# A change to a kernel

A Trainium2 kernel in Tile for eight cores. Each change is traced through the code before it is run; then its result is given, and at the end why.

## The inputs

From the reference program:

~~~python
kernel_name = 'mk_xattn_seq_d1_seqx_r2_03d48e'
~~~

The reference program's inputs, by name, type and shape, before any split over the cores:

~~~text
x: bfloat16 [4, 1024, 1024]
ctx_2048: bfloat16 [4, 1601, 1024]
mask_Bx1xSxS2_ff0: bfloat16 [4, 1, 1024, 1601]
L0_xattn_Wq: bfloat16 [1024, 1024]
L0_xattn_bq: bfloat16 [1024]
L0_xattn_Wk: bfloat16 [1024, 256]
L0_xattn_bk: bfloat16 [256]
L0_xattn_Wv: bfloat16 [1024, 256]
L0_xattn_bv: bfloat16 [256]
L0_xattn_Wo: bfloat16 [1024, 1024]
L0_xattn_bo: bfloat16 [1024]
L0_xattn_gamma: bfloat16 [1024]
L0_xattn_beta: bfloat16 [1024]
~~~

## The kernel

This version passes the check below.

~~~python
from contextlib import ExitStack
from concourse import bass, mybir
from concourse.libnrt import PhysicalAddress, logical_to_physical_core_id
from concourse.kernels.custom_comms.mesh import tile_mesh_allgather_device
from concourse.masks import make_identity
from concourse.replica_groups import get_dma_mask_from_physical
F32 = mybir.dt.float32
BF16 = mybir.dt.bfloat16
AF = mybir.ActivationFunctionType
ALU = mybir.AluOpType
P = 128
S = 1601
NS = 13
H = 1024
LB = 4
EPS = 1e-6
NARMS = 128
PB = 22
PB2 = 17
SCALE = 32 ** -0.5
RZ_LO, RZ_HI = 1e-30, 1e20
MASK_OFF, MASK_LO, MASK_HI = -300.0, -60.0, 20.0
def input_shard_spec():
    return {
        "x": (("core_a", "core_b"), "hbm", None),
        "ctx_2048": (("core_a", "core_b"), None, None),
        "mask_Bx1xSxS2_ff0": (("core_a", "core_b"), None, "hbm", None),
    }
def rows(s):
    return min(P, S - s * P)
def kernel(tc, ins, outs):
    nc = tc.nc
    x = ins["x"][0]
    ctx = ins["ctx_2048"][0]
    mask = ins["mask_Bx1xSxS2_ff0"][0, 0]
    wq, wk, wv, wo = (ins["L0_xattn_W" + c] for c in "qkvo")
    bq, bk, bv, bo = (ins["L0_xattn_b" + c] for c in "qkvo")
    gamma, beta = ins["L0_xattn_gamma"], ins["L0_xattn_beta"]
    out = outs[0]
    outer = ExitStack()
    es = ExitStack()
    with outer:
        const = outer.enter_context(tc.sbuf_pool(name="const", bufs=1))
        late = outer.enter_context(ExitStack())
        ec = es.enter_context
        outer.push(es)
        two = ec(tc.sbuf_pool(name="two", bufs=2))
        four = ec(tc.sbuf_pool(name="four", bufs=4))
        pp = ec(tc.sbuf_pool(name="pp", bufs=PB))
        ps_s = ec(tc.psum_pool(name="ps_s", bufs=3))
        ps_m = ec(tc.psum_pool(name="ps_m", bufs=1))
        x_sb = const.tile([P, LB, H], BF16, name="x_sb")
        wqp = const.tile([P, 2, 8, 4, P], BF16, name="wqp")
        wk_sb = const.tile([P, 8, 256], BF16, name="wk_sb")
        wv_sb = const.tile([P, 8, 256], BF16, name="wv_sb")
        brow = const.tile([10, P], BF16, name="brow")
        bvb = const.tile([P, 256], BF16, name="bvb")
        ctxT = const.tile([P, 8, NS * P], BF16, name="ctxT")
        KT = const.tile([P, 2, NS * P], BF16, name="KT")
        V = const.tile([P, NS + 1, 8, 34], BF16, name="V")
        vlast = const.tile([16, 2, 16, 34], BF16, name="vlast")
        klast = const.tile([P, 2, 64], BF16, name="klast")
        kpat = const.tile([P, 68], BF16, name="kpat")
        biasc = const.tile([P, 10], F32, name="biasc")
        mhalf = const.tile([P, 1], F32, name="mhalf")
        epst = const.tile([P, 1], F32, name="epst")
        rzall = const.tile([P, LB, 32], F32, name="rzall")
        mok = const.tile([P, 2, LB, 2], F32, name="mok")
        mcnt = const.tile([P, 3, LB, 2], F32, name="mcnt")
        ones = const.tile([P, 1], BF16, name="ones")
        okm = const.tile([P, 2 * LB * 32 + 4 * LB], F32, name="okm")
        flags = const.tile([1, 8, 16], F32, name="flags")
        ident = const.tile([P, P], BF16, name="ident")
        blocks = [(i * P, P) for i in range(LB)]
        NB = len(blocks)
        recv = [nc.dram_tensor(f"recv{i}", [8, n, H], BF16) for i, (_, n) in enumerate(blocks)]
        cc = ec(tc.collective(replica_groups=[list(range(8))], shared_outs=[r[:] for r in recv] + [flags[:]], sems=NB + 7))
        ec(tc.manual_schedule())
        early = ExitStack()
        outer.push(early)
        pp2 = early.enter_context(tc.sbuf_pool(name="pp2", bufs=PB2, side="right"))
        ps2 = ExitStack()
        outer.push(ps2)
        ps_x = [ps2.enter_context(tc.psum_pool(name="ps_x", bufs=1))]
        x_r = x.rearrange("(b p) h -> p b h", p=P)
        wq_r = wq[:, :].rearrange("(k p) n -> p k n", p=P)
        wk_r = wk[:, :].rearrange("(k p) n -> p k n", p=P)
        wv_r = wv[:, :].rearrange("(k p) n -> p k n", p=P)
        wo_r = wo[:, :].rearrange("(k p) n -> p k n", p=P)
        ld = nc.sync.dma_start
        ctx_nat = {}
        mask_nat = {}
        wq_st = {}
        def load_ctx(s):
            t = pp2.tile([P, H], BF16, name="q")
            ctx_nat[s] = t
            n = rows(s)
            ld(out=t[:n, :], in_=ctx[s * P : s * P + n, :])
        def load_mask(lb):
            t = two.tile([P, S], BF16, name="maskn")
            mask_nat[lb] = t
            ld(out=t[:], in_=mask[lb * P : (lb + 1) * P, :])
        def load_x(lb):
            ld(out=x_sb[:, lb, :], in_=x_r[:, lb, :])
        def load_wq(c, i):
            t = pp2.tile([P, H], BF16, name="q")
            wq_st[c, i] = t
            ld(out=t[:].rearrange("p (k n) -> p k n", k=2), in_=wq_r[:, 2 * i : 2 * i + 2, c * 512 : c * 512 + 512])
        def perm_wq(c, k, op):
            op(wqp[:, c, k].rearrange("p g (j d) -> p g j d", j=4), wq_st[c, k // 2][:, (k % 2) * 512 : (k % 2) * 512 + 512].rearrange("p (j g d) -> p g j d", j=4, g=4))
        ld(out=brow[0:4, :].rearrange("g (j d) -> g j d", j=4), in_=bq[0:512].rearrange("(j g d) -> g j d", j=4, g=4))
        ld(out=brow[4:8, :].rearrange("g (j d) -> g j d", j=4), in_=bq[512:1024].rearrange("(j g d) -> g j d", j=4, g=4))
        ld(out=brow[8:10, :], in_=bk[:].rearrange("(c n) -> c n", c=2))
        load_ctx(0)
        ld(out=wk_sb[:], in_=wk_r)
        load_x(0)
        for i in range(4):
            load_wq(0, i)
        load_ctx(1)
        load_mask(0)
        load_ctx(2)
        load_ctx(3)
        load_ctx(4)
        ld(out=bvb[:], in_=bv[None, :].to_broadcast([P, 256]))
        ld(out=wv_sb[:], in_=wv_r)
        for s in range(5, 9):
            load_ctx(s)
        load_x(1)
        for i in range(4):
            load_wq(1, i)
        warm = const.tile([P, 512], BF16, name="warm")[:]
        nc.vector.memset(warm, 0.0)
        make_identity(nc, ident[:])
        nc.vector.memset(V[:, :, :, 32:33], 1.0)
        nc.vector.memset(mhalf[:], -0.5)
        nc.vector.memset(ones[:], 1.0)
        nc.vector.memset(epst[:], EPS)
        nc.gpsimd.memset(kpat[:], 0.0)
        for j in range(4):
            nc.gpsimd.memset(kpat[32 * j : 32 * j + 32, :].rearrange("p (g w) -> p g w", w=17)[:, :, 4 * j : 4 * j + 1], 1.0)
        for c in range(2):
            nc.gpsimd.tensor_copy(vlast[:, c, :, 32:33], ident[:16, :16, None])
        xT = {}
        QT = {}
        emT = {}
        onat = {}
        flip = [0]
        now = [-1]
        def misc(shape, dt):
            flip[0] ^= 1
            pool = ps_x[0] if ps_x and flip[0] else ps_m
            return pool.tile(shape, dt, name="m")
        def chunks(n, cost, fn):
            return [(cost, lambda i=i: fn(i)) for i in range(n)]
        def warmup(n):
            t = ps_s.tile([P, 2, 512], F32, name="s")
            for i in range(n):
                nc.tensor.matmul(t[:, i % 2, :], warm[:, 0:P], warm, start=True, stop=True)
        def bias_item():
            t = misc([P, 10], BF16)
            nc.tensor.transpose(t[:], brow[:], ident[:10, :10])
            nc.vector.tensor_copy(biasc[:], t[:])
        def xt_item(lb, op=nc.vector.tensor_copy):
            def f(i):
                t = misc([P, 8, P], BF16)
                for k in range(8):
                    nc.tensor.transpose(t[:, k, :], x_sb[:, lb, k * P : (k + 1) * P], ident[:])
                xT[lb] = four.tile([P, 8, P], BF16, name="xT")
                op(xT[lb][:], t[:])
            return chunks(1, 1024, f)
        def ct_item(s, op=nc.vector.tensor_copy):
            def f(i):
                n = rows(s)
                t = misc([P, 8, P], BF16)
                src = ctx_nat.pop(s)
                for k in range(8):
                    nc.tensor.transpose(t[:, k, :n], src[:n, k * P : (k + 1) * P], ident[:n, :n])
                op(ctxT[:, :, s * P : s * P + n], t[:, :, :n])
            return chunks(1, 1024, f)
        def q_item(lb, c):
            st = {}
            def f(i):
                if i == 0:
                    st["t"] = misc([P, 4, P], F32)
                t = st["t"]
                for k in (2 * i, 2 * i + 1):
                    for g in range(4):
                        nc.tensor.matmul(t[:, g, :], wqp[:, c, k, g, :], xT[lb][:, k, :], start=(g == 0 and k == 0), stop=(g == 3 and k == 7))
                if i == 3:
                    q = two.tile([P, 4, P], BF16, name="QT", bufs=3)
                    QT[lb, c] = q
                    nc.vector.tensor_tensor(q[:], t[:], biasc[:, 4 * c : 4 * c + 4, None].to_broadcast([P, 4, P]), ALU.add)
            return chunks(4, 1024, f)
        def qg_item(lb, c, g):
            def f(i):
                t = misc([P, P], F32)
                for k in range(8):
                    nc.tensor.matmul(t[:], wqp[:, c, k, g, :], xT[lb][:, k, :], start=k == 0, stop=k == 7)
                if g == 0:
                    QT[lb, c] = two.tile([P, 4, P], BF16, name="QT", bufs=3)
                nc.vector.tensor_scalar(QT[lb, c][:, g, :], t[:], biasc[:, 4 * c + g : 4 * c + g + 1], None, ALU.add)
            return chunks(1, 1024, f)
        def k_item(ss, c):
            st = {}
            def f(i):
                if i == 0:
                    st["t"] = misc([P, 4, P], F32)
                t = st["t"]
                s = ss[i]
                n = rows(s)
                for k in range(8):
                    nc.tensor.matmul(t[:, i, :n], wk_sb[:, k, c * P : (c + 1) * P], ctxT[:, k, s * P : s * P + n], start=(i == 0 and k == 0), stop=(i == len(ss) - 1 and k == 7))
                if i == len(ss) - 1:
                    w = sum(rows(a) for a in ss)
                    nc.vector.tensor_scalar(KT[:, c, ss[0] * P : ss[0] * P + w], t[:].rearrange("p a b -> p (a b)")[:, 0:w], biasc[:, 8 + c : 9 + c], None, ALU.add)
                    if ss[-1] == NS - 1:
                        nc.vector.tensor_tensor(klast[:, c, :], kpat[:, 0:64], KT[:, c, S - 1 : S].to_broadcast([P, 64]), ALU.mult)
            return chunks(len(ss), 1024, f)
        v_done = {}
        def v_item(ss, c):
            st = {}
            def f(i):
                if i == 0:
                    st["t"] = misc([P, 4, P], F32)
                t = st["t"]
                s = ss[i]
                n = rows(s)
                for k in range(8):
                    nc.tensor.matmul(t[:n, i, :], ctxT[:, k, s * P : s * P + n], wv_sb[:, k, c * P : (c + 1) * P], start=(i == 0 and k == 0), stop=(i == len(ss) - 1 and k == 7))
                if i == len(ss) - 1:
                    m = len(ss)
                    nc.vector.tensor_tensor(
                        V[:n, ss[0] : ss[0] + m, 4 * c : 4 * c + 4, 0:32],
                        t[:n, 0:m, :].rearrange("p a (h d) -> p a h d", h=4),
                        bvb[:n, None, c * P : (c + 1) * P].to_broadcast([n, m, P]).rearrange("p a (h d) -> p a h d", h=4),
                        ALU.add,
                    )
                    v_done.update({(x, c): now[0] for x in ss if x != NS - 1})
            return chunks(len(ss), 1024, f)
        def vtail_item(c):
            def f(i):
                t = misc([P, 2, P], F32)
                c0 = c * P
                for k in range(8):
                    nc.tensor.matmul(t[64:128, 0, 0:64], ctxT[:, k, S - 65 : S - 1], wv_sb[:, k, c0 + 64 : c0 + 128], start=k == 0, stop=k == 7)
                for k in range(8):
                    nc.tensor.matmul(t[:16, 1, :], ctxT[:, k, S - 1 : S].to_broadcast([P, 16]), wv_sb[:, k, c0 : c0 + P], start=k == 0, stop=k == 7)
                nc.vector.tensor_tensor(
                    V[64:128, NS, 4 * c + 2 : 4 * c + 4, 0:32],
                    t[64:128, 0, 0:64].rearrange("p (h d) -> p h d", h=2),
                    bvb[64:128, c0 + 64 : c0 + 128].rearrange("p (h d) -> p h d", h=2),
                    ALU.add,
                )
                row = two.tile([16, P], BF16, name="vrow", bufs=1)
                nc.vector.tensor_tensor(row[:], t[:16, 1, :], bvb[:16, c0 : c0 + P], ALU.add)
                nc.vector.tensor_tensor(
                    vlast[:, c, :, 0:32].rearrange("p (j g) d -> p j g d", g=4),
                    row[:].rearrange("p (j d) -> p j d", j=4)[:, :, None, :].to_broadcast([16, 4, 4, 32]),
                    ident[:16, :16].rearrange("p (j g) -> p j g", g=4)[:, :, :, None].to_broadcast([16, 4, 4, 32]),
                    ALU.mult,
                )
                v_done[NS - 1, c] = now[0]
            return chunks(1, 1536, f)
        def m_item(lb, half):
            def f(i):
                if half == 0:
                    emT[lb] = four.tile([P, NS + 1, P], BF16, name="emT")
                t = misc([P, 8, P], BF16)
                mk = mask_nat[lb]
                for i in range(8 if half == 0 else 4):
                    s0 = (8 * half + i) * P
                    nc.tensor.transpose(t[:, i, :], mk[:, s0 : s0 + P], ident[:])
                if half == 1:
                    nc.tensor.transpose(t[0:64, 4, :], mk[:, S - 65 : S - 1], ident[:])
                    nc.tensor.transpose(t[64:128, 4, :], mk[:, S - 65 : S - 1], ident[:])
                    nc.tensor.transpose(t[:, 5, :], mk[:, S - 1 : S].to_broadcast([P, P]), ident[:])
                n = 8 if half == 0 else 6
                nc.scalar.activation(emT[lb][:, 8 * half : 8 * half + n, :], t[:, 0:n, :], AF.Exp)
            return chunks(1, 1024 if half == 0 else 896, f)
        def mask_range(lb, i):
            hf, kind = divmod(i, 3)
            m = mask_nat[lb][:, hf * 801 : min(S, hf * 801 + 801)]
            d = two.tile([P, 801], BF16, name="mscr", bufs=1)[:, 0 : min(801, S - hf * 801)]
            acc = mcnt[:, kind, lb, hf : hf + 1]
            if kind == 0:
                nc.vector.tensor_scalar(d, m, MASK_LO, 0.0, ALU.is_lt, ALU.add, accum_out=acc)
            elif kind == 1:
                nc.vector.tensor_scalar(d, m, MASK_OFF, 0.0, ALU.is_le, ALU.add, accum_out=acc)
            else:
                nc.vector.tensor_scalar(d, m, MASK_HI, 0.0, ALU.is_gt, ALU.add, accum_out=acc)
        def mask_ok():
            nc.vector.tensor_tensor(mok[:, 0], mcnt[:, 0], mcnt[:, 1], ALU.is_equal)
            nc.vector.tensor_scalar(mok[:, 1], mcnt[:, 2], 0.0, None, ALU.is_equal)
        phases = [(lb, c) for c in range(2) for lb in range(LB)]
        steps = [(ph, s) for ph in range(8) for s in range(NS)]
        NT = len(steps)
        first = [ph * NS for ph in range(8)]
        s_ps = {}
        p_sb = {}
        def scores(t, fill=0):
            ph, s = steps[t]
            lb, c = phases[ph]
            n = rows(s)
            tl = [ps_s.tile([P, 2, 512], F32, name="s") for _ in range(2)]
            for _ in range(fill):
                nc.tensor.matmul(tl[0][:, 0, :], ident[:], warm, start=True, stop=True)
            if s == NS - 1:
                for j in range(4):
                    r = slice(32 * j, 32 * j + 32)
                    o = slice(64 * (j // 2), 64 * (j // 2) + 64)
                    nc.tensor.matmul(tl[0][o, j % 2, :], KT[r, c, S - 65 : S - 1], QT[lb, c][r].rearrange("p g l -> p (g l)"), start=True, stop=True)
                for g in range(4):
                    nc.tensor.matmul(tl[1][:16, 0, 0:P], klast[:, c, 16 * g : 16 * g + 16], QT[lb, c][:, g, :], start=g == 0, stop=g == 3)
                s_ps[t] = tl
                return
            for j in range(4):
                r = slice(32 * j, 32 * j + 32)
                nc.tensor.matmul(tl[j // 2][:n, j % 2, :], KT[r, c, s * P : s * P + n], QT[lb, c][r].rearrange("p g l -> p (g l)"), start=True, stop=True)
            s_ps[t] = tl
        def expo(t, h):
            ph, s = steps[t]
            n = rows(s)
            pool = pp2 if (t < NS and h == 1) else pp
            p = pool.tile([P, 8, P], BF16, name="q" if pool is pp2 else "p")
            p_sb[t, h] = p
            if s == NS - 1:
                if h == 0:
                    nc.scalar.activation(p[:].rearrange("p a l -> p (a l)"), s_ps[t][0][:].rearrange("p a l -> p (a l)"), AF.Exp, scale=SCALE)
                else:
                    nc.scalar.activation(p[:16, 0, :], s_ps[t][1][:16, 0, 0:P], AF.Exp, scale=SCALE)
                return
            nc.scalar.activation(p[:n].rearrange("p a l -> p (a l)"), s_ps[t][h][:n].rearrange("p a l -> p (a l)"), AF.Exp, scale=SCALE)
        def on_pool(t, h):
            return h == 1 and t < NT - 6 and steps[t][1] != NS - 1 and (t < 13 or t % 2 == 1)
        def mult(t, h):
            ph, s = steps[t]
            lb = phases[ph][0]
            n = rows(s)
            p = p_sb[t, h]
            eng = nc.gpsimd if on_pool(t, h) else nc.vector
            if s == NS - 1:
                if h == 0:
                    eng.tensor_tensor(p[:], p[:], emT[lb][:, s, None, :].to_broadcast([P, 8, P]), ALU.mult)
                else:
                    eng.tensor_tensor(p[:16, 0, :], p[:16, 0, :], emT[lb][:16, NS, :], ALU.mult)
                return
            eng.tensor_tensor(p[:n], p[:n], emT[lb][:n, s, None, :].to_broadcast([n, 8, P]), ALU.mult)
        av_ps = {}
        av_done = {}
        def av_chunk(ph, h, t):
            lb, c = phases[ph]
            s = steps[t][1]
            n = rows(s)
            if s == 0:
                pool = ps_m if (ph, h) == (7, 1) else av_pool[0]
                av_ps[ph, h] = pool.tile([P, 8, 33], F32, name="m")
            a = av_ps[ph, h]
            if s == NS - 1:
                p = p_sb[t, 0]
                q = p_sb[t, 1]
                if h == 1:
                    p_sb.pop((t, 0))
                    p_sb.pop((t, 1))
                o = slice(64 * h, 64 * h + 64)
                for i in range(8):
                    nc.tensor.matmul(a[:, i, :], p[o, i, :], V[o, s + h, 4 * c + 2 * h + i // 4, 0:33], start=False, stop=False)
                nc.tensor.matmul(a[:], q[:16, 0, :], vlast[:, c, 8 * h : 8 * h + 8, 0:33], start=False, stop=True)
            else:
                p = p_sb.pop((t, h))
                for i in range(8):
                    nc.tensor.matmul(a[:, i, :], p[:n, i, :], V[:n, s, 4 * c + 2 * h + i // 4, 0:33], start=(s == 0 and i == 0), stop=False)
            if s == NS - 1:
                if lb not in onat:
                    onat[lb] = four.tile([P, 32, 32], BF16, name="onat")
                h0 = 16 * c + 8 * h
                rz = rzall[:, lb, h0 : h0 + 8, None]
                nc.vector.reciprocal(rz, a[:, :, 32:33])
                nc.vector.tensor_tensor(onat[lb][:, h0 : h0 + 8, :], a[:, :, 0:32], rz.to_broadcast([P, 8, 32]), ALU.mult)
                av_done[ph, h] = now[0]
        oT = {}
        yt = {}
        stt = {}
        L = {}
        def open_late():
            early.close()
            L["one"] = lp = late.enter_context(tc.sbuf_pool(name="late", bufs=1, side="right"))
            L["two"] = late.enter_context(tc.sbuf_pool(name="late2", bufs=2, side="right"))
            for nm, shape in (("wo", [P, 8, H]), ("bo", [P, H]), ("ga", [P, H]), ("be", [P, H])):
                L[nm] = lp.tile(shape, BF16, name="l_" + nm)
            ld(out=L["wo"][:], in_=wo_r)
            for nm, src in (("bo", bo), ("ga", gamma), ("be", beta)):
                ld(out=L[nm][:], in_=src[None, :].to_broadcast([P, H]))
        def ot_part(lb, k0, k1, t, op):
            if lb not in oT:
                oT[lb] = L["two"].tile([P, 8, P], BF16, name="oT", bufs=3)
            o = onat[lb][:].rearrange("p h d -> p (h d)")
            for k in range(k0, k1):
                nc.tensor.transpose(t[:, k - k0, :], o[:, k * P : (k + 1) * P], ident[:])
            op(oT[lb][:, k0:k1, :], t[:, 0 : k1 - k0, :])
        def ot_item(lb, k0, k1):
            return chunks(1, 128 * (k1 - k0), lambda i: ot_part(lb, k0, k1, misc([P, 8, P], BF16), nc.vector.tensor_copy))
        def xb_pre(lb):
            yt[lb] = two.tile([P, H], F32, name="yt", bufs=1)
            nc.gpsimd.tensor_tensor(yt[lb][:], x_sb[:, lb, :], L["bo"][:], ALU.add)
        def op_item(lb, hf):
            st = {}
            cs = slice(hf * 512, hf * 512 + 512)
            def f(i):
                if i == 0:
                    st["t"] = misc([P, 512], F32)
                t = st["t"]
                for k in (2 * i, 2 * i + 1):
                    nc.tensor.matmul(t[:], oT[lb][:, k, :], L["wo"][:, k, cs], start=k == 0, stop=k == 7)
                if i == 3:
                    if hf == 0:
                        stt[lb] = two.tile([P, 2, 6], F32, name="stt")
                    nc.vector.tensor_tensor(yt[lb][:, cs], t[:], yt[lb][:, cs], ALU.add)
                    nc.vector.bn_stats(stt[lb][:, hf, :], yt[lb][:, cs])
                    if hf == 1:
                        finish(lb)
            return chunks(4, 1024, f)
        yc = {}
        def pre_item(hf):
            lb = LB - 1
            st = {}
            cs = slice(hf * 512, hf * 512 + 512)
            def f(i):
                if i == 0:
                    st["t"] = misc([P, 512], F32)
                t = st["t"]
                if i == 0:
                    nc.tensor.matmul(t[:], ident[:], x_sb[:, lb, cs], start=True, stop=False)
                    nc.tensor.matmul(t[:], ident[:], L["bo"][:, cs], start=False, stop=False)
                else:
                    for k in (2 * i - 2, 2 * i - 1):
                        nc.tensor.matmul(t[:], oT[lb][:, k, :], L["wo"][:, k, cs], start=False, stop=k == 3)
                if i == 2:
                    if hf == 0:
                        yc["hi"] = L["one"].tile([P, H], BF16, name="ychi")
                        yc["lo"] = L["one"].tile([P, H], BF16, name="yclo")
                    nc.vector.tensor_copy(yc["hi"][:, cs], t[:])
                    nc.vector.tensor_tensor(yc["lo"][:, cs], t[:], yc["hi"][:, cs], ALU.subtract)
            return chunks(3, 1024, f)
        def yc_add(o, hf):
            cs = slice(hf * 512, hf * 512 + 512)
            nc.tensor.matmul(o, ident[:], yc["hi"][:, cs], start=True, stop=False)
            nc.tensor.matmul(o, ident[:], yc["lo"][:, cs], start=False, stop=False)
        def moments(lb):
            mv = two.tile([P, 2], F32, name="mv")
            nc.vector.bn_aggr(mv[:], stt[lb][:].rearrange("p a b -> p (a b)"))
            ve = two.tile([P, 1], F32, name="ve")
            nc.vector.tensor_scalar(ve[:], mv[:, 1:2], EPS, None, ALU.add)
            rs = two.tile([P, 1], F32, name="rs")
            nc.gpsimd.tensor_tensor(rs[:], ve[:], mhalf[:], ALU.pow)
            return mv, rs
        dveq = []
        def finish(lb):
            y = yt[lb]
            ob = L["two"].tile([P, H], BF16, name="ob")
            st = {}
            def mom():
                st["m"] = moments(lb)
            def center(cs):
                nc.vector.scalar_tensor_tensor(y[:, cs], y[:, cs], st["m"][0][:, 0:1], L["ga"][:, cs], ALU.subtract, ALU.mult)
            def shift(cs):
                nc.vector.scalar_tensor_tensor(ob[:, cs], y[:, cs], st["m"][1][:, 0:1], L["be"][:, cs], ALU.mult, ALU.add)
            dveq.append(mom)
            for f in (center, shift):
                for cs in (slice(0, 512), slice(512, 1024)):
                    dveq.append(lambda f=f, cs=cs: f(cs))
            dveq.append(lambda: gather(lb, ob))
            if lb < LB - 2:
                dveq.append(lambda: xb_pre(lb + 1))
        def gather(blk, ob):
            r0, n = blocks[blk]
            last = blk == NB - 1
            for arm in tc.SwitchCoreId([mybir.EngineType.Pool, mybir.EngineType.SP], n=NARMS):
                rank = arm.logical % 8
                first_id = arm.logical - rank
                phys = [logical_to_physical_core_id(first_id + r, arm.node_id_4, trn_type="TRN2") for r in range(8)]
                masks = [get_dma_mask_from_physical(phys[r], phys[0]) for r in range(8)]
                if rank == 0:
                    nc.sync.dma_start(out=out[0, r0 : r0 + n, :], in_=ob[:n])
                    if blk == 0:
                        cc.wait_entry_barrier(synchronizes=[recv[blk][:]])
                    if not last:
                        total = sum(bin(m).count("1") for m in masks[1:])
                        cc.wait_inc(cc.sems[blk], total, acquire=[recv[blk][:]])
                    for r in range(1, 8):
                        if last:
                            cc.wait_inc(cc.sems[blk + r - 1], bin(masks[r]).count("1"), acquire=[recv[blk][r]])
                        b = (r % 2) * 512 + r0
                        nc.sync.dma_start(out=out[r // 2, b : b + n, :], in_=recv[blk][r])
                else:
                    to = PhysicalAddress.from_phys(phys[0])
                    sem = cc.sems[blk + rank - 1 if last else blk]
                    cc.remote_dma(recv[blk][rank], ob[:n], remote_sem=sem, pid=to.pnc, routing_id=to.rid, dma_engine_mask=masks[rank])
        def true_max_path():
            with ExitStack() as fs:
                fe = fs.enter_context
                sb = fe(tc.sbuf_pool(name="f_sb", bufs=2))
                psa = fe(tc.psum_pool(name="f_psa", bufs=4))
                psb = fe(tc.psum_pool(name="f_psb", bufs=2))
                fe(tc.manual_schedule())
                mine = nc.dram_tensor("f_mine", [LB * P, H], BF16)
                every = nc.dram_tensor("f_every", [8 * LB * P, H], BF16)
                for lb in range(LB):
                    mk = sb.tile([P, S], BF16, name="mk")
                    nc.sync.dma_start(out=mk[:], in_=mask[lb * P : (lb + 1) * P, :])
                    t = psa.tile([P, 8, P], BF16, name="pa")
                    for k in range(8):
                        nc.tensor.transpose(t[:, k, :], x_sb[:, lb, k * P : (k + 1) * P], ident[:])
                    xt = sb.tile([P, 8, P], BF16, name="xt")
                    nc.vector.tensor_copy(xt[:], t[:])
                    on = sb.tile([P, 32, 32], BF16, name="on")
                    for c in range(2):
                        t = psa.tile([P, 4, P], F32, name="pa")
                        for g in range(4):
                            for k in range(8):
                                nc.tensor.matmul(t[:, g, :], wqp[:, c, k, g, :], xt[:, k, :], start=(g == 0 and k == 0), stop=(g == 3 and k == 7))
                        q = sb.tile([P, 4, P], BF16, name="q")
                        nc.vector.tensor_tensor(q[:], t[:], biasc[:, 4 * c : 4 * c + 4, None].to_broadcast([P, 4, P]), ALU.add)
                        for j in range(4):
                            for g in range(4):
                                r = slice(32 * j, 32 * j + 32)
                                sc = sb.tile([P, S], F32, name="sc")
                                for s0 in range(0, S, 512):
                                    n = min(512, S - s0)
                                    t = psa.tile([P, 512], F32, name="pa")
                                    nc.tensor.matmul(t[:, :n], q[r, g, :], KT[r, c, s0 : s0 + n], start=True, stop=True)
                                    nc.vector.scalar_tensor_tensor(sc[:, s0 : s0 + n], t[:, :n], SCALE, mk[:, s0 : s0 + n], ALU.mult, ALU.add)
                                top = sb.tile([P, 1], F32, name="top")
                                nc.vector.tensor_reduce(top[:], sc[:], mybir.AxisListType.X, ALU.max, negate=True)
                                pr = sb.tile([P, S], BF16, name="pr")
                                nc.scalar.activation(pr[:], sc[:], AF.Exp, bias=top[:])
                                pT = sb.tile([P, NS, P], BF16, name="pT")
                                for ss in (range(0, 8), range(8, NS)):
                                    t = psa.tile([P, 8, P], BF16, name="pa")
                                    for i, s in enumerate(ss):
                                        n = rows(s)
                                        nc.tensor.transpose(t[:n, i, :], pr[:, s * P : s * P + n], ident[:])
                                        nc.vector.tensor_copy(pT[:n, s, :], t[:n, i, :])
                                a = psb.tile([P, 33], F32, name="pb")
                                for s in range(NS):
                                    n = rows(s)
                                    nc.tensor.matmul(a[:], pT[:n, s, :], V[:n, s, 4 * c + j, 0:33], start=s == 0, stop=s == NS - 1)
                                rz = sb.tile([P, 1], F32, name="rz")
                                nc.vector.reciprocal(rz[:], a[:, 32:33])
                                nc.vector.tensor_scalar(on[:, 16 * c + 4 * j + g, :], a[:, 0:32], rz[:], None, ALU.mult)
                    t = psa.tile([P, 8, P], BF16, name="pa")
                    for k in range(8):
                        nc.tensor.transpose(t[:, k, :], on[:].rearrange("p h d -> p (h d)")[:, k * P : (k + 1) * P], ident[:])
                    ot = sb.tile([P, 8, P], BF16, name="ot")
                    nc.vector.tensor_copy(ot[:], t[:])
                    y = sb.tile([P, H], F32, name="y")
                    st = sb.tile([P, 2, 6], F32, name="st")
                    nc.vector.tensor_tensor(y[:], x_sb[:, lb, :], L["bo"][:], ALU.add)
                    for hf in range(2):
                        cs = slice(hf * 512, hf * 512 + 512)
                        t = psa.tile([P, 512], F32, name="pa")
                        for k in range(8):
                            nc.tensor.matmul(t[:], ot[:, k, :], L["wo"][:, k, cs], start=k == 0, stop=k == 7)
                        nc.vector.tensor_tensor(y[:, cs], t[:], y[:, cs], ALU.add)
                        nc.vector.bn_stats(st[:, hf, :], y[:, cs])
                    mv = sb.tile([P, 2], F32, name="mv")
                    nc.vector.bn_aggr(mv[:], st[:].rearrange("p a b -> p (a b)"))
                    rs = sb.tile([P, 1], F32, name="rs")
                    nc.vector.tensor_scalar(rs[:], mv[:, 1:2], EPS, None, ALU.add)
                    nc.gpsimd.tensor_tensor(rs[:], rs[:], mhalf[:], ALU.pow)
                    nc.vector.scalar_tensor_tensor(y[:], y[:], mv[:, 0:1], L["ga"][:], ALU.subtract, ALU.mult)
                    ob = sb.tile([P, H], BF16, name="ob")
                    nc.vector.scalar_tensor_tensor(ob[:], y[:], rs[:, 0:1], L["be"][:], ALU.mult, ALU.add)
                    nc.sync.dma_start(out=mine[lb * P : (lb + 1) * P, :], in_=ob[:])
                tile_mesh_allgather_device(tc, every[:], mine[:], replica_groups=[list(range(8))])
                nc.sync.dma_start(out=out[:, :, :].rearrange("b l h -> (b l) h"), in_=every[:])
        NZ = LB * 32
        fl = {}
        def check_z(c0, c1):
            z = rzall[:].rearrange("p a h -> p (a h)")[:, c0:c1]
            nc.gpsimd.tensor_scalar(okm[:, c0:c1], z, RZ_LO, None, ALU.is_ge)
            nc.gpsimd.tensor_scalar(okm[:, NZ + c0 : NZ + c1], z, RZ_HI, None, ALU.is_le)
        def check_early():
            check_z(0, NZ - 16)
            nc.gpsimd.tensor_copy(okm[:, 2 * NZ :], mok[:].rearrange("p a b c -> p (a b c)"))
        def check_last():
            check_z(NZ - 16, NZ)
            okr = okm[:, 0 : 2 * NZ].rearrange("p (a z) -> p a z", a=2)
            ok = const.tile([P, 2], F32, name="oke")
            fl["ok"] = ok
            nc.vector.tensor_reduce(ok[:, 0:1], okr[:, :, 0 : NZ - 16], mybir.AxisListType.XY, ALU.min)
            nc.vector.tensor_reduce(ok[:, 1:2], okm[:, 2 * NZ :], mybir.AxisListType.X, ALU.min)
            okr = okm[:, 0 : 2 * NZ].rearrange("p (a z) -> p a z", a=2)
            okl = const.tile([P, 1], F32, name="okl")
            nc.vector.tensor_reduce(okl[:], okr[:, :, NZ - 16 : NZ], mybir.AxisListType.XY, ALU.min)
            nc.vector.tensor_tensor(okl[:], okl[:], fl["ok"][:, 0:1], ALU.mult)
            okb = const.tile([P, 1], BF16, name="okb")
            nc.vector.tensor_tensor(okb[:], okl[:], fl["ok"][:, 1:2], ALU.mult)
            fl["okb"] = okb
        def send_flag():
            t = ps_m.tile([1, 1], F32, name="m")
            nc.tensor.matmul(t[:], fl["okb"][:], ones[:], start=True, stop=True)
            mine = const.tile([1, 16], F32, name="mine")
            nc.vector.tensor_copy(mine[:], t[:].to_broadcast([1, 16]))
            cc.remote_dma_broadcast_einops(flags[:], mine[:], remote_sem=cc.sems[NB + 6], repeat="R p f -> S p R f")
        def recv_flag():
            cc.wait_inc(cc.sems[NB + 6], 16, acquire=[flags[:]])
            low = const.tile([1, 1], F32, name="low")
            nc.vector.tensor_reduce(low[:], flags[:, :, 0], mybir.AxisListType.X, ALU.min)
            bad = const.tile([1, 1], mybir.dt.int32, name="bad")
            nc.vector.tensor_scalar(bad[:], low[:], float(P), None, ALU.is_lt)
            return bad
        def run(item):
            for _, f in item:
                f()
        warmup(10)
        bias_item()
        run(ct_item(0))
        run(k_item([0], 0))
        run(xt_item(0))
        for k in range(8):
            perm_wq(0, k, nc.vector.tensor_copy if k % 2 == 0 else nc.scalar.copy)
        run(q_item(0, 0))
        scores(0)
        work = []
        def add(e, d, item, ready=None):
            work.append([e, d, item, ready])
        for t in range(11):
            add(t, t + 1 if t < 4 else t, k_item([t + 2], 0))
            if t + 3 < NS:
                add(t, t + 1 if t < 4 else t, ct_item(t + 3))
            if t == 4:
                add(t, t + 1, xt_item(1))
            if t in (5, 6, 8, 9):
                add(t, t + 1, qg_item(1, 0, (5, 6, 8, 9).index(t)))
        made = {}
        def mark(key, item):
            c, f = item[-1]
            def g():
                f()
                made[key] = now[0]
            item[-1] = (c, g)
            return item
        def after(key, gap=2, also=None):
            return lambda: now[0] >= made.get(key, 999) + gap and (also is None or also())
        def done(ph):
            return lambda: av_done.get((ph, 1), 999) < now[0]
        quads = [(0, 1, 2, 3), (4, 5, 6, 7), (8, 9, 10, 11), (12,)]
        add(11, 12, m_item(1, 0))
        add(11, 13, m_item(1, 1))
        for ss in ((0, 1), (2, 3), (4, 5), (6, 7)):
            add(11, 99, v_item(ss, 0))
        add(13, 99, xt_item(2))
        for ss in ((8, 9), (10, 11), (12,)):
            add(11, 99, v_item(ss, 0))
        add(11, 99, vtail_item(0))
        add(17, 24, q_item(2, 0))
        add(21, 25, m_item(2, 0))
        add(21, 26, m_item(2, 1))
        add(23, 35, xt_item(3))
        add(26, 48, k_item(quads[0], 1))
        add(27, 37, q_item(3, 0))
        add(32, 38, m_item(3, 0))
        add(32, 39, m_item(3, 1))
        add(34, 50, q_item(0, 1))
        add(36, 53, k_item(quads[1], 1))
        add(39, 54, v_item(quads[0], 1))
        add(44, 57, k_item(quads[2], 1))
        add(47, 58, v_item(quads[1], 1))
        add(50, 61, k_item(quads[3], 1))
        add(52, 63, q_item(1, 1))
        add(54, 66, v_item(quads[2], 1))
        add(57, 68, v_item(quads[3], 1))
        add(57, 69, vtail_item(1))
        add(60, 76, q_item(2, 1))
        add(65, 999, mark("o0", ot_item(0, 0, 8)), done(4))
        add(65, 999, op_item(0, 0), after("o0"))
        add(65, 999, op_item(0, 1))
        add(70, 999, mark("o3", ot_item(3, 0, 4)))
        add(73, 89, q_item(3, 1))
        add(74, 999, pre_item(0))
        add(74, 999, pre_item(1))
        add(78, 999, mark("o1", ot_item(1, 0, 8)), done(5))
        add(78, 999, op_item(1, 0), after("o1"))
        add(78, 999, op_item(1, 1))
        add(91, 999, mark("o2", ot_item(2, 0, 8)), done(6))
        add(91, 999, op_item(2, 0), after("o2", 1, lambda: not dveq))
        add(91, 999, op_item(2, 1))
        av = [(ph, h, ph * NS + s) for ph in range(8) for h in range(2) for s in range(NS) if (ph, h) != (7, 1)]
        av7 = [(7, 1, 7 * NS + s) for s in range(NS)]
        side = {}
        def at(t, f, *a):
            side.setdefault(t, []).append((f, a))
        for s in range(9, NS):
            at(s - 8, load_ctx, s)
        at(4, load_mask, 1)
        for i in range(8):
            at(14 + i, perm_wq, 1, i, nc.vector.tensor_copy)
        at(12, load_x, 2)
        at(12, load_x, 3)
        at(18, load_mask, 2)
        at(28, load_mask, 3)
        for lb in range(LB):
            at(50 + 6 * lb, load_mask, lb)
            for i in range(6):
                at(54 + 6 * lb + i, mask_range, lb, i)
        at(78, mask_ok)
        at(NT - 4, check_early)
        at(63, xb_pre, 0)
        av_pool = []
        AV_START = 12
        def v_ok(a, t):
            return v_done.get((steps[a[2]][1], phases[a[0]][1]), 999) < t
        opening = [False]
        partial = [False]
        def av_ready(a, t):
            ph, h, ta = a
            lag = 4 if on_pool(ta, h) else 3 - (h == 0 and steps[ta][1] != NS - 1)
            if t >= NT - 6:
                lag = 2
            return t >= AV_START and ta + lag <= t and v_ok(a, t) and (ta != first[ph] or (ph, h) == (7, 1) or (opening[0] and max(av_done.values(), default=-1) < t))
        def run_av(t, n):
            used = 0
            while av and n > 0 and av_ready(av[0], t):
                if not av_pool:
                    if partial[0]:
                        return used
                    ps2.close()
                    ps_x.clear()
                    av_pool.append(ec(tc.psum_pool(name="ps_a", bufs=1)))
                av_chunk(*av.pop(0))
                used += 400
                n -= 1
            while av7 and n > 0 and not work and av_ready(av7[0], t):
                av_chunk(*av7.pop(0))
                used += 400
                n -= 1
            return used
        def step_work(t, budget):
            now[0] = t
            for f, a in side.get(t, ()):
                f(*a)
            ended = 0
            for _ in range(2 if t >= first[7] else 1):
                if dveq:
                    dveq.pop(0)()
            backlog = len(p_sb)
            eager = t >= first[6] and (not work or not av or av[0][0] < 7)
            opening[0] = False
            left = budget - run_av(t, 5 if eager else 2 if backlog < 18 or t >= first[7] else 3 if backlog < 26 else 4)
            while work:
                e, d, item, ready = work[0]
                late_ = any(w[1] <= t for w in work)
                if not late_ and (e > t or left < 512 or (ready and not ready()) or ended >= (3 if ps_x else 1)):
                    break
                c, f = item.pop(0)
                f()
                left -= c
                partial[0] = bool(item)
                if not item:
                    work.pop(0)
                    ended += 1
            opening[0] = True
            left -= run_av(t, max(1, int(left // 400)))
            return budget - left
        def p_room(t, h):
            cap = PB - 1
            while sum(1 for k in p_sb if not (k[0] < NS and k[1] == 1)) >= cap and not (t < NS and h == 1):
                if av and v_ok(av[0], 998) and (av_pool or not partial[0]):
                    if not av_pool:
                        run_av(t, 1)
                    else:
                        av_chunk(*av.pop(0))
                else:
                    run(work.pop(0)[2])
                    partial[0] = False
        now[0] = 0
        for f, a in side.pop(0, ()):
            f(*a)
        expo(0, 0)
        run(ct_item(1))
        expo(0, 1)
        run(m_item(0, 0))
        run(k_item([1], 0))
        scores(1)
        run(m_item(0, 1))
        run(ct_item(2))
        mult(0, 0)
        for t in range(1, NT):
            if t == 40:
                open_late()
            p_room(t, 0)
            expo(t, 0)
            mult(t - 1, 1)
            used = step_work(t, 1200 if t > NS and steps[t][1] == NS - 1 else 2500)
            if t + 1 < NT:
                scores(t + 1, max(0, -(-(1300 - used) // 512)) if steps[t][1] != NS - 1 else 0)
            p_room(t, 1)
            expo(t, 1)
            mult(t, 0)
        mult(NT - 1, 1)
        lb = LB - 1
        while work or dveq:
            while dveq:
                dveq.pop(0)()
            if work:
                run(work.pop(0)[2])
        sq = two.tile([P, 1], F32, name="sq")
        nc.scalar.activation(sq[:], epst[:], AF.Sqrt)
        both = ps_s.tile([P, 2, 512], F32, name="s")
        yp = [both[:, 0, :]]
        spare = both[:, 1, :]
        yc_add(yp[0], 0)
        def dummy(n):
            for _ in range(n):
                nc.tensor.matmul(spare, ident[:], x_sb[:, 0, 0:512], start=True, stop=True)
        dummy(2)
        while len(av) > 1:
            av_chunk(*av.pop(0))
        dummy(2)
        while av:
            av_chunk(*av.pop(0))
        yp.append(ps_s.tile([P, 2, 512], F32, name="s")[:, 0, :])
        yc_add(yp[1], 1)
        while len(av7) > 1:
            av_chunk(*av7.pop(0))
        stt[lb] = two.tile([P, 2, 6], F32, name="stt")
        fresh = ps_s.tile([P, 2, 8, P], BF16, name="s")
        for k0 in (4, 6):
            ot_part(lb, k0, k0 + 2, fresh[:, (k0 - 4) // 2], nc.scalar.copy)
            if av7:
                av_chunk(*av7.pop(0))
            for hf in range(2):
                for k in (k0, k0 + 1):
                    nc.tensor.matmul(yp[hf], oT[lb][:, k, :], L["wo"][:, k, hf * 512 : hf * 512 + 512], start=False, stop=k == 7)
                if k0 == 6:
                    nc.vector.bn_stats(stt[lb][:, hf, :], yp[hf])
        mv = two.tile([P, 2], F32, name="mv")
        nc.vector.bn_aggr(mv[:], stt[lb][:].rearrange("p a b -> p (a b)"))
        sd = two.tile([P, 1], F32, name="sd")
        nc.scalar.activation(sd[:], mv[:, 1:2], AF.Sqrt, bias=epst[:])
        rs = two.tile([P, 1], F32, name="rs")
        nc.vector.reciprocal(rs[:], sd[:])
        nm = two.tile([P, 1], F32, name="nm")
        nc.vector.scalar_tensor_tensor(nm[:], mv[:, 0:1], -1.0, rs[:], ALU.mult, ALU.mult)
        ob = L["two"].tile([P, H], BF16, name="ob")
        nn = L["two"].tile([P, H], BF16, name="oT", bufs=3)
        y = two.tile([P, H], F32, name="yt", bufs=1)
        A, B, C = slice(0, 512), slice(512, 768), slice(768, 1024)
        nc.scalar.activation(nn[:, C], yp[1][:, 256:512], AF.Identity, scale=rs[:, 0:1], bias=nm[:, 0:1])
        nc.scalar.activation(nn[:, B], yp[1][:, 0:256], AF.Identity, scale=rs[:, 0:1], bias=nm[:, 0:1])
        nc.gpsimd.tensor_tensor(nn[:, C], nn[:, C], L["ga"][:, C], ALU.mult)
        nc.gpsimd.tensor_tensor(ob[:, C], nn[:, C], L["be"][:, C], ALU.add)
        nc.vector.scalar_tensor_tensor(y[:, A], yp[0], mv[:, 0:1], L["ga"][:, A], ALU.subtract, ALU.mult)
        nc.vector.scalar_tensor_tensor(ob[:, A], y[:, A], rs[:, 0:1], L["be"][:, A], ALU.mult, ALU.add)
        nc.vector.tensor_tensor(nn[:, B], nn[:, B], L["ga"][:, B], ALU.mult)
        nc.vector.tensor_tensor(ob[:, B], nn[:, B], L["be"][:, B], ALU.add)
        check_last()
        gather(NB - 1, ob)
        send_flag()
        bad = recv_flag()
        es.close()
        unsafe = nc.values_load(bad[0:1, 0:1], min_val=0, max_val=1, skip_runtime_bounds_check_because="the comparison yields 0 or 1")
        with tc.If(unsafe != 0, preferred_fallthrough_block=False):
            true_max_path()
~~~

## The check

Each version is built for the chip and then run in the instruction-level simulator with its race detector on. The run must end, and the outputs must be finite and agree with the reference within bounds. A version can fail by a data race, a semaphore race, a deadlock, NaN or inf, wrong values, a read of memory that it has not written, or a refusal by the build. The simulator fills memory that was never written with NaN and refuses most reads of bytes that still belong to an earlier tile. Tile gives a tile its slot at its first write; tiles of one tag take their slots in the order in which the code first writes them, while other ready work may be reordered; a deadlock over slots is found when the kernel is built. The race detector takes semaphore waits and drains, with what follows from them, as order. Queue order serves between TensorE's matmuls and transposes, except in the row-tile case below; on another engine it does not order a compute instruction's write after an earlier compute instruction's read, whatever the distance. It also counts as data races, when nothing orders them, two engines on one PSUM bank and 32-partition quadrant, reads included; two matmuls from different row tiles of one tiling mode into one bank and quadrant; and two Pool instructions in which different Q7 cores both read or both write the same 16 partitions, the cores being counted from each operand's start partition. A wait on an engine's compute instruction covers its earlier compute instructions. Most reads of SBUF or PSUM bytes last written under another tensor's name are refused, padding included.

## Change 1, to the kernel above

~~~diff
--- before.py
+++ after.py
@@ -317,18 +317,20 @@
                 r = slice(32 * j, 32 * j + 32)
                 nc.tensor.matmul(tl[j // 2][:n, j % 2, :], KT[r, c, s * P : s * P + n], QT[lb, c][r].rearrange("p g l -> p (g l)"), start=True, stop=True)
             s_ps[t] = tl
+        def in_pp2(t, h):
+            return h == 1 and t < NS + 4 and t != NS - 1
         def expo(t, h):
             ph, s = steps[t]
             n = rows(s)
-            pool = pp2 if (t < NS and h == 1) else pp
+            if s == NS - 1 and h == 1:
+                p = p_sb[t, h] = two.tile([16, P], BF16, name="p16", bufs=3)
+                nc.scalar.activation(p[:], s_ps[t][1][:16, 0, 0:P], AF.Exp, scale=SCALE)
+                return
+            pool = pp2 if in_pp2(t, h) else pp
             p = pool.tile([P, 8, P], BF16, name="q" if pool is pp2 else "p")
             p_sb[t, h] = p
             if s == NS - 1:
-                if h == 0:
-                    nc.scalar.activation(p[:].rearrange("p a l -> p (a l)"), s_ps[t][0][:].rearrange("p a l -> p (a l)"), AF.Exp, scale=SCALE)
-                else:
-                    nc.scalar.activation(p[:16, 0, :], s_ps[t][1][:16, 0, 0:P], AF.Exp, scale=SCALE)
-                return
+                n = P
             nc.scalar.activation(p[:n].rearrange("p a l -> p (a l)"), s_ps[t][h][:n].rearrange("p a l -> p (a l)"), AF.Exp, scale=SCALE)
         def on_pool(t, h):
             return h == 1 and t < NT - 6 and steps[t][1] != NS - 1 and (t < 13 or t % 2 == 1)
@@ -342,7 +344,7 @@
                 if h == 0:
                     eng.tensor_tensor(p[:], p[:], emT[lb][:, s, None, :].to_broadcast([P, 8, P]), ALU.mult)
                 else:
-                    eng.tensor_tensor(p[:16, 0, :], p[:16, 0, :], emT[lb][:16, NS, :], ALU.mult)
+                    eng.tensor_tensor(p[:], p[:], emT[lb][:16, NS, :], ALU.mult)
                 return
             eng.tensor_tensor(p[:n], p[:n], emT[lb][:n, s, None, :].to_broadcast([n, 8, P]), ALU.mult)
         av_ps = {}
@@ -364,7 +366,7 @@
                 o = slice(64 * h, 64 * h + 64)
                 for i in range(8):
                     nc.tensor.matmul(a[:, i, :], p[o, i, :], V[o, s + h, 4 * c + 2 * h + i // 4, 0:33], start=False, stop=False)
-                nc.tensor.matmul(a[:], q[:16, 0, :], vlast[:, c, 8 * h : 8 * h + 8, 0:33], start=False, stop=True)
+                nc.tensor.matmul(a[:], q[:], vlast[:, c, 8 * h : 8 * h + 8, 0:33], start=False, stop=True)
             else:
                 p = p_sb.pop((t, h))
                 for i in range(8):
@@ -737,12 +739,7 @@
             return used
         def step_work(t, budget):
             now[0] = t
-            for f, a in side.get(t, ()):
-                f(*a)
             ended = 0
-            for _ in range(2 if t >= first[7] else 1):
-                if dveq:
-                    dveq.pop(0)()
             backlog = len(p_sb)
             eager = t >= first[6] and (not work or not av or av[0][0] < 7)
             opening[0] = False
@@ -761,10 +758,17 @@
                     ended += 1
             opening[0] = True
             left -= run_av(t, max(1, int(left // 400)))
+            for f, a in side.get(t, ()):
+                f(*a)
+            for _ in range(2 if t >= first[7] else 1):
+                if dveq:
+                    dveq.pop(0)()
             return budget - left
         def p_room(t, h):
             cap = PB - 1
-            while sum(1 for k in p_sb if not (k[0] < NS and k[1] == 1)) >= cap and not (t < NS and h == 1):
+            if in_pp2(t, h):
+                return
+            while sum(1 for k in p_sb if not in_pp2(*k) and (k[1] == 0 or steps[k[0]][1] != NS - 1)) >= cap:
                 if av and v_ok(av[0], 998) and (av_pool or not partial[0]):
                     if not av_pool:
                         run_av(t, 1)
~~~

### Trace

1. The diff, hunk by hunk.
 - `in_pp2(t, h)`: new predicate `h == 1 and t < NS + 4 and t != NS - 1`, that is t in 0..11 and 13..16.
 - `expo`: the last subtile's h=1 tile becomes `[16, P]`, tag `p16`, pool `two`, 3 slots. The h=1 tiles of t=13..16 move from `pp` (tag `p`) to `pp2` (tag `q`, `PB2 = 17` slots). For s=12, h=0 the code sets `n = P`.
 - `mult`, `av_chunk`: `p[:16, 0, :]` and `q[:16, 0, :]` become `p[:]` and `q[:]`.
 - `step_work`: the `side` calls and the `dveq` pops move from before the work to after the last `run_av`.
 - `p_room`: returns at once for pp2 tiles; its count leaves out pp2 and p16 tiles.

2. The `p16` tile: does every read find written bytes of the right shape? `nc.scalar.activation(p[:], s_ps[t][1][:16, 0, 0:P]...)` writes all 16 x 128. `mult` reads `emT[lb][:16, NS, :]`, also 16 x 128, and the matmul's stationary is `q[:]`, K=16, M=128. The moving `vlast[:, c, 8*h : 8*h+8, 0:33]` has 16 partitions, so shapes agree. All operands start at partition 0, so no quadrant difference arises. For h=0, `n = P` gives `p[:128]` from `s_ps[t][0][:128]`, the same range as the old full slices; the four row-tile matmuls fill halves 0:64 and 64:128 of both columns.

3. Can `p16` run out of its 3 slots? They are written at t=12, 25, 38, and a fourth at t=51 needs phase 0's last h=1 chunk done. That question only matters if the run reaches t=51. The growth is 3 x 256 B = 768 B per partition; the total of all pools is not formed here, being small growth.

4. Moved `side` calls: does any consumer now come before its producer? `load_ctx(9..12)` run in steps 1..4; `ct_item(9)` has e=6 and is traced at step 6, after. `load_mask(1)` at step 4 precedes `m_item(1,0)` at 11. `perm_wq(1,k)` ends at step 21, `q_item(0,1)` has e=34. `xb_pre(0)` at 63 precedes `op_item(0,0)` at 65. Each `dveq` pop at the end of step t stands where the old pop at the start of t+1 stood, and the `not dveq` test sees the same queue except around t=91, where it only delays. No KeyError appears on these paths.

5. Next, tag `q`: 17 slots. Who holds them? Opening loads: ctx 0..8 (9), `load_wq(0,0..3)` (4), `load_wq(1,0..3)` (4): exactly 17. By t=1, ctx 0..2 and the four `wq_st[0,*]` have been read out for the last time. Each ctx tile ends at its `ct_item`. The four `wq_st[1,*]` end only in `perm_wq(1, k)` at steps 14..21, two k per tile (`wq_st[c, k // 2]`): `wq_st[1,0]` is released after k=1, that is in step 15.

6. Work up to t=11, by hand (budget 2500, 1024 per chunk). Steps 1..3 run k2/ct3, k3/ct4, k4/ct5; step 4 is forced by deadlines to k5, ct6, k6, ct7; step 5 xt1, k7, ct8; 6 qg0, k8, ct9; 7 qg1, k9, ct10; 8 k10, ct11; 9 qg2, k11, ct12; 10 qg3, k12. All ctx slots are therefore free by t=9. Holders then: p(0..11, 1) = 12 tiles after expo(11,1), plus four wq tiles = 16. In the passing kernel p(12,1) made 17, which agrees with `PB2 = 17`, and t=13 onwards went to `pp`. Now p(12,1) is in `p16`, so 16 remain after t=12.

7. Does AV free any h=1 tile of phase 0 by t=14? `av` lists all 13 chunks of (0,0) before (0,1), so the first release of an h=1 tile in pp2 is the 14th chunk.
 - Step 11: m(1,0), m(1,1), then v(0,1) chunk 0.
 - Step 12: v(0,1) chunk 1 sets `v_done` to 12; v(2,3) chunk 0 leaves 452. `v_ok` asks `12 < 12`: none.
 - Step 13: the first `run_av` finds `ta == first[0]` with `opening[0]` False: none. Then v(2,3) ends, v(4,5) begins, `partial[0]` is True. The second call is ready, but `if partial[0]: return used`: none.
 - Step 14: v(4,5) ends, v(6,7) begins; partial again: none.
 So zero chunks are issued, against 14 needed.

8. Could `p_room` force them? At (14,0) the count is the h=0 tiles 0..13, 14 in all, under `cap` 21. At (13,1) and (14,1) `if in_pp2(t, h): return` leaves before the loop. Nothing is forced.

9. The slot count then. expo(13,1) takes the 17th slot: p(0..11,1), p(13,1), wq x4. Step 14 issues `perm_wq(1, 0, ...)`, which reads `wq_st[1,0]` but is not its last reader. expo(14,1) asks for an 18th tile of tag `q`. The earliest release is `perm_wq(1, 1)` on VectorE, in step 15's `side`.

10. Can VectorE reach that release? Iteration 15 emits expo(15,0), then `mult(14, 1)`, then `step_work(15)`. `on_pool(14, 1)` needs t < 13 or odd t; 14 is even, so `mult(14, 1)` is on VectorE, before perm_wq(1,1). It reads p(14,1), which expo(14,1) must write, and that waits for the slot. In written order the perm cannot pass the waiting multiply. The code enters `tc.manual_schedule()`, which points to written order. The cycle is: activation -> slot -> perm -> queue behind mult -> activation.

11. Would a reordering scheduler escape? perm_wq(1,1) itself depends on no p tile, so hoisting it would free a slot; the manual schedule makes that improbable. The move of `side` to the step's end does not decide step 14, since k=1 belongs to step 15 either way.

12. Ranking: the slot cycle is certain in written order and met at t=14, before the late-pool handover at t=40 or any output. The remaining edits (p16, dveq) show no fault. The forecast is a deadlock over the `q` slots of `pp2`, most likely reported by the build.

Verdict before the run: it deadlocks (chance of passing: 6 in 100).

### Result

The version deadlocked.

~~~text
concourse.bass_interp.DeadlockException: Deadlock detected!
Tile q_889 (needed by I-890, InstActivation from kernel.py::334) is waiting for a slot of tag 'q' (without tag= or offset=, a tile's tag is its name) of pool 'pp2' (bufs=17); all of that tag's slots are held by q_181, q_183, q_185, q_187, q_312, q_392, q_426, q_460, q_516, q_559, q_602, q_644, q_676, q_718, q_751, q_796, q_858.
If the tiles on a line above must be live at the same time, raise bufs= for their tag or give some of them another tag.
Core 0, ins I-893, InstActivation from kernel.py::334 deadlocked waiting for instruction I-890, InstActivation from kernel.py::334 to start in instruction I-893
Core 0, ins I-894, InstTensorTensor from kernel.py::349 deadlocked waiting for instruction I-890, InstActivation from kernel.py::334 to complete in instruction I-894
Core 0, ins I-903, InstTensorTensor from kernel.py::232 deadlocked waiting for instruction I-894, InstTensorTensor from kernel.py::349 to start in instruction I-903
Core 0, ins I-914, InstTensorCopy from kernel.py::169 deadlocked waiting for instruction I-903, InstTensorTensor from kernel.py::232 to start in instruction I-914
Core 0, ins I-915, BassTilePoolBoundary (release boundary of pool ps_x) from kernel.py::729 deadlocked waiting for instruction I-914, InstTensorCopy from kernel.py::169 to complete in instruction I-915
Core 0, ins I-916, BassTilePoolBoundary (alloc boundary of pool ps_a) from kernel.py::731 deadlocked waiting for instruction I-915, BassTilePoolBoundary (release boundary of pool ps_x) from kernel.py::729 to complete in instruction I-916
Core 0, ins I-920, InstMatmult from kernel.py::373 deadlocked waiting for instruction I-916, BassTilePoolBoundary (alloc boundary of pool ps_a) from kernel.py::731 to complete in instruction I-920
Core 0, ins I-921, InstMatmult from kernel.py::373 deadlocked waiting for instruction I-916, BassTilePoolBoundary (alloc boundary of pool ps_a) from kernel.py::731 to complete in instruction I-921
[cut]
~~~

## Trying a fix

Steps 9 and 10 found it: `q_889` is p(14,1), and the 17 held slots are p(0..11,1), p(13,1) and four `wq_st[1,*]`; I-894 is `mult(14, 1)`. `NS + 4` is the fault; `NS + 1` keeps p(13,1), the one extra tile that `PB2 = 17` admits.

~~~diff
--- before.py
+++ after.py
@@ -319,5 +319,5 @@
             s_ps[t] = tl
         def in_pp2(t, h):
-            return h == 1 and t < NS + 4 and t != NS - 1
+            return h == 1 and t < NS + 1 and t != NS - 1
         def expo(t, h):
             ph, s = steps[t]
~~~

No `q` tile follows p(13,1), so the seventeenth slot suffices. Tiles from p(14,1) return to `pp`, where `p_room` keeps its cap of 21 against 22 slots. By hand, the count first forces AV chunks at t=23, and p(13,1), read by the fortieth chunk, is spent well before t=40 closes `pp2`. The `p16` slots add 768 bytes; the late pools leave roughly 2 KiB by hand count. The remaining risk is a fault in the moved `side` and `dveq` calls that the deadlock hid. Chance of passing: 86 in 100.

The patched version passed the check.

The pass confirms that with `NS + 1` the `q` slots suffice and that no second fault of the check lay behind the deadlock; it was not run on a chip. The patch cures the fault. It gives up the move of p(14..16,1) to `pp2`. Raising `PB2` to 20 would give those tiles slots, but it takes 6 KiB more per partition. By hand count only about 4.5 KiB is free beside `pp2` under the roughly 208 KiB that the Trainium skill calls usable, so it probably does not fit; it is untried. The forecast's chunk counts and byte totals were not printed by the run.

## Why change 1 failed

The deciding rule is the message's: a tile waits until its tag has a free slot. The queue behind that wait follows the written order, which `tc.manual_schedule()` keeps. Before the change, `pool = pp2 if (t < NS and h == 1)` stopped at t=12: 13 tiles and four weight tiles filled the tag exactly. The printed lines do not name `perm_wq(1, 1)`, the earliest release; that it stands behind I-894 follows from the code.

On a chip. The build stops while the instructions are being ordered, so no program exists and nothing reaches a chip.

The trace in hindsight. The forecast was right. Steps 5 to 10 decided it, and their counts hold.

Step 4 is false in "Each `dveq` pop at the end of step t stands where the old pop at the start of t+1 stood": `scores(t + 1)`, `expo(t, 1)`, `mult(t, 0)`, `expo(t + 1, 0)` and `mult(t, 1)` lie between, so the pop is issued earlier. Nothing in the finding used it.

Step 11's doubt about hoisting is settled: I-903 waits for I-894 to start, so VectorE kept its written order. The doubts about `p16` and the moved calls close too, as the patched version keeps both and passed.

To carry over. When a change routes more tiles into a tag sized exactly to its peak, count live holders at each new first write, and check that the release needed is not queued behind a reader of the tile that waits for the slot.
